# A change to a kernel

A Trainium2 kernel in raw Bass. Each change is traced through the code before it is run; then its result is given, and at the end why.

## The inputs

From the reference program:

~~~python
kernel_name = 'mk_adaln_d1_jaxref_r4_52f4b9'
_drawn_inputs = setup_inputs
def setup_inputs(seed: int=0):
    np.random.seed(seed)
    _w = jnp.asarray
    def _L0_attn_setup():
        import jax, jax.numpy as jnp
        import numpy as np
        EPS = 1e-15
        HEAD_DIM = 32
        PAD_VAL = 1.0
        key = jax.random.key(seed)
        k1, k2, k3, k4 = jax.random.split(key, 4)
        B, N, C = (2, 1024, 512)
        s = 1.0 / np.sqrt(C).astype(np.float32)
        x = jax.random.normal(k1, (B, N, C), jnp.float32)
        w_qkv = jax.random.normal(k2, (3 * C, C), jnp.float32) * s
        w_proj = jax.random.normal(k3, (C, C), jnp.float32) * s
        b_proj = jax.random.normal(k4, (C,), jnp.float32) * 0.01
        return {'x': x, 'w_qkv': w_qkv, 'w_proj': w_proj, 'b_proj': b_proj}
    _L0_attn_in = _L0_attn_setup()
    def _L0_ffn_setup():
        import jax, jax.numpy as jnp
        import numpy as np
        TOP_K = 2
        key = jax.random.key(seed)
        ks = jax.random.split(key, 4)
        G, S, F, E, H = (4, 512, 512, 8, 512)
        return {'x': jax.random.normal(ks[0], (G, S, F), dtype=jnp.float32), 'router_logits': jax.random.normal(ks[1], (F, E), dtype=jnp.float32) * 0.02, 'gating_einsum': jax.random.normal(ks[2], (E, 2, H, F), dtype=jnp.float32) * 0.02, 'linear': jax.random.normal(ks[3], (E, H, F), dtype=jnp.float32) * 0.02, 'per_expert_scale': jnp.ones((E,), dtype=jnp.float32), 'router_scale': jnp.ones((F,), dtype=jnp.float32)}
    _L0_ffn_in = _L0_ffn_setup()
    _L0_c = _w((lambda *s: np.random.randn(*s).astype(np.float32) * 0.05)(2, 512))
    _L0_wmod = _w((lambda *s: np.random.randn(*s).astype(np.float32) * 0.05)(512, 6 * 512) * 512 ** (-0.5))
    _d = {'L0_attn_x': _L0_attn_in['x'], 'L0_attn_w_qkv': _L0_attn_in['w_qkv'], 'L0_attn_w_proj': _L0_attn_in['w_proj'], 'L0_attn_b_proj': _L0_attn_in['b_proj'], 'L0_ffn_router_logits': _L0_ffn_in['router_logits'], 'L0_ffn_gating_einsum': _L0_ffn_in['gating_einsum'], 'L0_ffn_linear': _L0_ffn_in['linear'], 'L0_ffn_per_expert_scale': _L0_ffn_in['per_expert_scale'], 'L0_ffn_router_scale': _L0_ffn_in['router_scale'], 'L0_c': _L0_c, 'L0_wmod': _L0_wmod}
    _x0 = _d['L0_attn_x']
    _d['L0_attn_x'] = jax.random.normal(jax.random.fold_in(jax.random.key(seed), 1), (2, 4096, 512), dtype=_x0.dtype)
    del _x0
    return _d
def setup_inputs(seed=0):
    import zlib
    import numpy as np
    out = dict(_drawn_inputs(seed))
    spreads = {'L0_ffn_per_expert_scale': (1.0, 0.6), 'L0_ffn_router_scale': (1.0, 0.6)}
    factors = {'L0_attn_w_qkv': 8.0,
     'L0_attn_w_proj': 7.993,
     'L0_attn_b_proj': 8.0,
     'L0_ffn_router_logits': 6.807,
     'L0_ffn_gating_einsum': 5.853,
     'L0_ffn_linear': 5.858,
     'L0_c': 4.628,
     'L0_wmod': 4.646}
    for name, (base, spread) in spreads.items():
        noise = np.random.default_rng([zlib.crc32(name.encode()), seed]).standard_normal(out[name].shape)
        drawn = base * np.exp(spread * noise) if base else spread * noise
        out[name] = jnp.asarray(drawn.astype(out[name].dtype))
    for name, factor in factors.items():
        out[name] = (out[name] * factor).astype(out[name].dtype)
    return out
~~~

## The kernel

This version passes the check below. Parts that the changes do not touch are left out, as marked.

~~~python
from contextlib import ExitStack
import numpy as np
import concourse.bass as bass
from concourse import mybir
F32 = mybir.dt.float32
F32R = mybir.dt.float32r
BF16 = mybir.dt.bfloat16
I32 = mybir.dt.int32
U32 = mybir.dt.uint32
ALU = mybir.AluOpType
ACT = mybir.ActivationFunctionType
AX = mybir.AxisListType
P = 128
B, S, C = 2, 4096, 512
E, H = 8, 512
HEAD = 32
BLK = 32
NT = B * S
FC = C // P
GT = 512
TPG = GT // P
NG = NT // GT
GPB = NG // B
# ... lines 24 to 28 left out
EW = FC * 2 * H + (H // P) * C
# ... lines 30 to 34 left out
PER_PIECE = QW // UNIT
NBLK = P // BLK
CAP = NT + P
ROW = 528
W_AT, TOK_AT = C, C + E
META = 12
ITEMS = (2 * NT + E * (P - 1)) // P
# ... lines 42 to 50 left out
def at_least(eng, sem, value):
    if isinstance(value, int) and value <= 0:
        return
    eng.wait_ge(sem, value)
class Steps:
    def __init__(self, eng, sem, each):
        self.eng, self.sem, self.each = eng, sem, each
    def begin(self, turn, missing=0):
        self.base, self.n, self.at = turn * self.each - missing, 0, {}
# ... lines 60 to 63 left out
    def after(self, name, wait=at_least):
        wait(self.eng, self.sem, self.base + self.at[name])
    def settle(self, wait=at_least):
        wait(self.eng, self.sem, self.base + self.n)
    def end(self, missing=0):
        assert self.n == self.each - missing, (self.n, self.each)
def build(nc, x, c_t, wmod, wqkv, wproj, b_proj, r_w, r_scale, pes, moe_w, out):
# ... lines 71 to 76 stand in the diff
    def sb(stack, name, shape, dt, side=None):
        return stack.enter_context(nc.sbuf_tensor(name, shape, dt, side=side) if side else nc.sbuf_tensor(name, shape, dt))
    def sem(name):
        return keep.enter_context(nc.semaphore(name))
    bank = [keep.enter_context(nc.psum_tensor(f"bank{i}", [P, 512], F32)) for i in range(8)]
    ident = sb(keep, "ident", [P, P], F32)
    before = sb(keep, "before", [P, P], BF16)
    ones = sb(keep, "ones", [P, P], BF16)
    headmask = sb(keep, "headmask", [P, P], F32)
# ... lines 86 to 92 stand in the diff
    wproj_f = sb(keep, "wproj_f", [P, FC, C], F32)
    ones_f = sb(keep, "ones_f", [P, P], F32)
    k_sum = sb(keep, "k_sum", [P, C], F32)
    kv = sb(keep, "kv", [P, B, C], F32)
    ksums = sb(keep, "ksums", [P, B, FC, BLK], F32)
    rw = sb(keep, "rw", [P, FC, BLK], F32)
    rscale = sb(keep, "rscale", [P, FC], F32)
    pes_bc = sb(keep, "pes_bc", [P, E], F32)
    next_row = sb(keep, "next_row", [P, E], F32)
# ... lines 102 to 108 stand in the diff
    z_lo = sb(ph1, "z_lo", [P, TPG, C], F32R)
    zk = sb(ph1, "zk", [P, FC, C], F32)
    z_hl = [z_hi, z_lo]
    assert TPG == FC
    wq = [sb(ph1, f"wq_{k}", [P, 2 * FC * C], F32R) for k in ("hi", "lo")]
    raw = sb(ph1, "raw", [P, 2, QW], F32)
    sp_hl = [sb(ph1, f"split_{k}", [P, QW], F32R) for k in ("hi", "lo")]
    xg = sb(ph1, "xg", [P, TPG, C], F32)
    hf = [sb(ph1, f"hf{i}", [P, FC, P], F32) for i in range(2)]
    h_t = [[sb(ph1, f"h_t{i}_{k}", [P, FC, GT], F32R) for k in ("hi", "lo")] for i in range(2)]
# ... lines 119 to 124 stand in the diff
    mod_cols = [modbc_flat[:, m * C:(m + 1) * C] for m in range(2)]
# ... lines 126 to 132 stand in the diff
    lnv = sb(ph1, "lnv", [P, TPG], F32)
    y0 = sb(ph1, "y0", [P, TPG], F32)
    nt1 = sb(ph1, "nt1", [P, TPG], F32)
    nt2 = sb(ph1, "nt2", [P, TPG], F32)
    ph1.close()
    kvp = [sb(ph2, f"kvp_{k}", [P, B, FC, C], F32R) for k in ("hi", "lo")]
    def tile2(name, dt=F32R):
        return sb(ph2, name, [P, FC, GT], dt)
    on = [[tile2("on0_hi"), tile2("on0_lo")]]
    qb = [tile2(f"qb{i}", F32) for i in range(2)]
    xb = [sb(ph2, "xb0", [P, TPG, C], F32)]
    on.append([tile2("on1_hi"), tile2("on1_lo")])
# ... lines 145 to 152 stand in the diff
    rec = sb(ph2, "rec", [P, GT], F32)
    onf = [sb(ph2, f"onf{i}", [P, GT], F32) for i in range(HG)]
    x1 = sb(ph2, "x1", [P, TPG, C], F32)
    lnt = [sb(ph2, f"lnt{i}", [P, C], F32) for i in range(2)]
    rows = [sb(ph2, f"rows{i}", [P, TPG, ROW], F32) for i in range(2)]
    kvp_f = [[rows[b][:, t, 0:C] for t in range(TPG)] for b in range(B)]
    h2t = sb(ph2, "h2t", [P, TPG, C], F32)
    sq_out = sb(ph2, "sq_out", [P, C], F32)
    lg_t = sb(ph2, "lg_t", [P, GT], F32)
    ss = sb(ph2, "ss", [P, TPG], F32)
    off_out = sb(ph2, "off_out", [P, C], F32)
    sum2, off2, mean2 = (sb(ph2, f"rows_{i}", [P, TPG], F32) for i in ("sum", "off", "mean"))
    ve2, ln2, y2, na2, rstd2 = (sb(ph2, f"ln2_{i}", [P, TPG], F32) for i in range(5))
    ve3, ln3, y3, na3, rs3 = (sb(ph2, f"rms_{i}", [P, TPG], F32) for i in range(5))
    lg, mx, dl, ex, em, wts, pos = (sb(ph2, f"route_{i}", [P, TPG, E], F32) for i in range(7))
    oh = sb(ph2, "oh", [P, 2, TPG, E], F32)
    chosen = sb(ph2, "chosen", [P, 2, TPG, E], F32)
    ix = sb(ph2, "ix", [P, TPG, E], U32)
    mkb = sb(ph2, "mkb", [P, TPG, E], BF16)
    rn, rrn = (sb(ph2, f"sum_{i}", [P, TPG], F32) for i in range(2))
    dest = [sb(ph2, f"dest{i}", [P, 2, TPG], U32) for i in range(2)]
# ... lines 174 to 179 stand in the diff
    x_t = [sb(ph3, f"x_t_{k}", [P, C], F32R) for k in ("hi", "lo")]
    act_t = [sb(ph3, f"act_t_{k}", [P, H], F32R) for k in ("hi", "lo")]
    gact = sb(ph3, "gact", [P, H], F32)
# ... lines 183 to 192 left out
    def f32(ap):
        return ap.bitcast(F32)
    T_B, QK_B, ZK_B = bank[0:2], bank[2:4], bank[4:8]
# ... lines 196 to 205 left out
    s_qst, s_wst, s_zst = sem("q_stored"), sem("split_stored"), sem("zero_stored")
    s_passed = sem("waits_passed")
    s_id, s_vset, s_cexp, s_silu, s_modpe, s_modrow, s_colpe, s_col = (
# ... lines 209 to 214 stand in the diff
    s_q, s_qe = sem("q_done"), sem("q_taken")
    s_k, s_ke, s_klo, s_ksum1 = sem("k_done"), sem("k_taken"), sem("k_lo_ready"), sem("k_added")
    s_zhi, s_zlo, s_zk, s_zka = sem("z_hi_ready"), sem("z_lo_ready"), sem("zk_done"), sem("zk_added")
# ... lines 218 to 220 left out
        sem("prep_step"), sem("kv_ready"), sem("kv_done"), sem("kvp_done"),
        sem("kvp_ready"), sem("kvp_hi_ready"), sem("kvp_lo_ready"), sem("sel_ready"))
    s_q2, s_x2, s_x1st = sem("q_back"), sem("x_back"), sem("x1_stored")
# ... lines 224 to 230 stand in the diff
    s_var3, s_seed3, s_aln3, s_ex, s_dl = sem("rms_ready"), sem("rms_seed"), sem("scalar_rms_step"), sem("exp_ready"), sem("logits_less_max")
    s_mk, s_rank, s_ranku = sem("mask_ready"), sem("rank_done"), sem("rank_taken")
    s_rowm, s_free, s_dest = sem("row_numbers"), sem("rows_cleared"), sem("dest_ready")
# ... lines 234 to 244 left out
    def wait_apart(eng, sem, value):
        at_least(eng, sem, value)
        if not isinstance(value, int):
            eng.sem_inc(s_passed, 1)
    def group_rows(t, g):
        return t[bass.ds(g * GT, GT), :].rearrange("(t p) c -> p t c", p=P)
    def has(g, ahead):
        return not isinstance(g, int) or g + ahead < NG
    def run_groups1(eng, group1, between=None):
        for g in range(3):
            group1(g, g % 2, 0)
            if between:
                between(g)
        with eng.Fori(1, GPB // 2 - 1) as j:
            group1(2 * j + 1, 1, 0)
            group1(2 * j + 2, 0, 0)
        group1(GPB - 1, 1, 0)
        group1(GPB, 0, 1)
        with eng.Fori(GPB // 2, NG // 2 - 2) as j:
            group1(2 * j + 1, 1, 1)
# ... lines 265 to 270 stand in the diff
        return isinstance(g, int) and g == GPB
    def run_groups2(eng, group2, before_last=None):
        for g in range(NG):
            if before_last and g == NG - 1:
                before_last()
            group2(g, g % 2)
    def run_items(eng, item, ring=RING):
        for i in range(1, ring + 2):
            item(i, i % ring)
        with eng.Fori(1, (ITEMS - 3) // ring) as j:
            for u in range(ring):
                item(ring * j + 2 + u, (2 + u) % ring)
        for i in range((ITEMS - 3) // ring * ring + 2, ITEMS):
            item(i, i % ring)
    def rows_back(i):
        return 16 * (NBLK + 1) * ((i // DEPTH if isinstance(i, int) else i >> 3) + 1)
    assert DEPTH == 8
    def batch_of(g):
        return g // GPB
    def phase1_over(eng):
        eng.wait_ge(s_zk, TPG * NG)
        eng.wait_ge(s_ksum1, TPG * NG)
# ... lines 293 to 298 stand in the diff
        eng.wait_ge(s_x1st, 16 * NG)
        eng.wait_ge(s_zst, 32)
        eng.wait_ge(s_it, ITEM_STEPS)
    ITEM_STEPS = 5 + E - 1 + 11
    block = keep.enter_context(nc.Block())
    @block.sync
    def _(sp):
# ... lines 306 to 320 left out
        def load_x1(g):
            sp.wait_ge(s_T, TPG * g)
            sp.wait_ge(s_zlo, TPG * g)
            sp.dma_start(xg[:, :, :], group_rows(x, g)).then_inc(s_x, 16)
        load_x1(1)
        def load_expert_raw(g, s, odd):
# ... lines 327 to 330 left out
            first = (2 * odd + s) * PER_PIECE
            for kind in range(3):
# ... lines 333 to 335 left out
                f, n, at = chunks[0] % FC, len(chunks), (chunks[0] - first) * UNIT
                for b in range(NBLK):
                    unit = 2 * FC + b if kind == 2 else 2 * b + kind
# ... lines 339 to 347 left out
            load_expert_raw(0, s, 0)
        for b in range(B):
            sp.dma_start(gab[:, b, :], b_proj.partition_broadcast(P)).then_inc(s_const, 16)
# ... lines 351 to 366 stand in the diff
            sp.wait_ge(s_qe, FC * (g + 1))
            sp.dma_start(qd[bass.ds(g * P, P), :], qf[par][:, :, :].rearrange("p f t -> p (f t)")).then_inc(s_qst, 16)
        def other_weights(g):
# ... lines 370 to 373 left out
        run_groups1(sp, group1, between=other_weights)
        phase1_over(sp)
        def load_q(g, par):
            wait_apart(sp, s_q2, 16 * g)
            wait_apart(sp, s_on, HG * (g - 1))
# ... lines 379 to 385 stand in the diff
        load_x(1, 1)
        sp.wait_ge(s_padi, 1)
        sp.dma_start(out[NT:NT + P, :], padrow[:, 0:C]).then_inc(s_zst, 16)
        sp.wait_ge(s_padi, 2)
        sp.dma_start(xs[E * CAP:E * CAP + P, :], padrow[:, :]).then_inc(s_zst, 16)
        def group2(g, par):
# ... lines 392 to 394 left out
            sp.wait_ge(s_x1, TPG * (g + 1))
            sp.dma_start(group_rows(out, g), x1[:, :, :]).then_inc(s_x1st, 16)
# ... lines 397 to 409 left out
        def early_weights():
            sp.wait_ge(s_on, HG * NG)
            for n in GATE_UP:
                sp.wait_ge(s_x1, TPG * (NG - 1) + n)
                load_weights(0, 0, n)
        run_groups2(sp, group2, before_last=early_weights)
# ... lines 416 to 418 left out
        for e in range(E):
            r = sp.value_load(pad_to[0:1, e:e + 1], min_val=0, max_val=E * CAP)
            sp.dma_start(xs[bass.ds(r, P), :], padrow[:, :]).then_inc(s_pad, 16)
        phase2_over(sp)
        sp.wait_ge(s_pad, 16 * E)
        def load_rows(i, at):
# ... lines 425 to 428 left out
            for b in range(NBLK):
                sp.dma_start(xrow[at][b * BLK:(b + 1) * BLK, :].rearrange("i (a n) -> i a n", a=NBLK),
                             xs[bass.ds(r, P), b * P:(b + 1) * P].rearrange("(a i) n -> i a n", a=NBLK)).then_inc(s_xr[at], 16)
# ... lines 432 to 472 left out
        sp.wait_ge(s_add, 16 * ITEMS)
    @block.gpsimd
    def _(pool):
        pool.memset(silu_c[:, :, :], 0.0).then_inc(s_silu0, 1)
        pool.memset(ident[:, :], 0.0).then_inc(s_id, 1)
        pool.memset(before[:, :], 1.0).then_inc(s_id, 1)
        pool.memset(ones[:, :], 1.0).then_inc(s_id, 1)
        pool.memset(headmask[:, :], 1.0).then_inc(s_id, 1)
        pool.memset(rw[:, :, E:], 0.0).then_inc(s_id, 1)
        pool.wait_ge(s_id, 5)
        pool.affine_select(out=ident[:, :], in_=ident[:, :], compare_op=ALU.not_equal, fill=1.0, base=0,
                           pattern=[[-1, P]], channel_multiplier=1).then_inc(s_id, 1)
        pool.affine_select(out=before[:, :], in_=before[:, :], compare_op=ALU.is_gt, fill=0.0, base=0,
                           pattern=[[1, P]], channel_multiplier=-1).then_inc(s_id, 1)
        blocks = headmask[:, :].rearrange("p (a n) -> p a n", n=HEAD)
        pool.affine_select(out=blocks, in_=blocks, compare_op=ALU.is_ge, fill=0.0, base=0,
                           pattern=[[-HEAD, P // HEAD], [0, HEAD]], channel_multiplier=1).then_inc(s_id, 1)
        pool.wait_ge(s_id, 8)
        pool.affine_select(out=blocks, in_=blocks, compare_op=ALU.is_ge, fill=0.0, base=HEAD - 1,
                           pattern=[[HEAD, P // HEAD], [0, HEAD]], channel_multiplier=-1).then_inc(s_id, 1)
        pool.iota(iota_e[:, :], [[1, E]], base=0, channel_multiplier=0, allow_small_or_imprecise_dtypes=True).then_inc(s_id, 1)
# ... lines 494 to 500 stand in the diff
        for j in range(NBLK):
            pool.wait_ge(s_addf, 1 + j)
            pool.affine_select(out=add_f[:, :], in_=add_f[:, :], compare_op=ALU.not_equal, fill=1.0, base=-j * BLK,
                               pattern=[[-1, E]], channel_multiplier=1).then_inc(s_addf, 1)
        def low_expert(g, s):
            pool.wait_ge(s_hi, FC + 2 * g + s + 1)
            pool.tensor_tensor(sp_hl[1][:, :], raw[:, s, :], f32(sp_hl[0][:, :]), ALU.subtract).then_inc(s_elo, 1)
        def low_z(g, t):
            pool.wait_ge(s_zhi, TPG * g + t + 1)
            pool.tensor_tensor(z_hl[1][:, t, :], xg[:, t, :], f32(z_hl[0][:, t, :]), ALU.subtract).then_inc(s_zlo, 1)
        def low_k(g, t):
            pool.wait_ge(s_ke, TPG * g + t + 1)
            pool.tensor_tensor(k_hl[t % 2][1][:, :], k_f[t % 2][:, :], f32(k_hl[t % 2][0][:, :]), ALU.subtract).then_inc(s_klo, 1)
        def add_k(g, t):
            if isinstance(g, int) and g % GPB == 0 and t == 0:
                if g:
                    pool.wait_ge(s_ksb, g // GPB)
                pool.tensor_copy(k_sum[:, :], k_f[t % 2][:, :]).then_inc(s_ksum1, 1)
            else:
                pool.wait_ge(s_ksum1, TPG * g + t)
                pool.tensor_tensor(k_sum[:, :], k_sum[:, :], k_f[t % 2][:, :], ALU.add).then_inc(s_ksum1, 1)
# ... lines 522 to 540 left out
        def mod_rows(g):
            if g == 0:
                pool.wait_ge(s_modrow, 5)
                for k, of in enumerate((mod_held, mod_all, mod_more, mod_held)):
                    pool.dma_start(mod_d[:, k * C:(k + 1) * C], of[k * BLK:k * BLK + B, :]).then_inc(s_modst, 16)
            elif g == 1:
                pool.wait_ge(s_modst, 16 * 4)
                for b in range(B):
                    pool.dma_start(modbc[:, b, :, :].rearrange("p m n -> p (m n)"), mod_d[b, :].partition_broadcast(P)).then_inc(s_modbc, 16)
            else:
                pool.wait_ge(s_modbc, 16 * B)
                pool.wait_ge(s_const, 16 * 5)
                for b in range(B):
                    pool.tensor_tensor(gab[:, b, :], modbc[:, b, 0, :], gab[:, b, :], ALU.mult).then_inc(s_gab, 1)
        for t in range(TPG):
            low_z(0, t)
        run_groups1(pool, group1, between=mod_rows)
        phase1_over(pool)
        for i in range(2):
            pool.memset(rows[i][:, :, C:], 0.0).then_inc(s_free, 1)
        pool.memset(den_eps[:, :], DEN_EPS).then_inc(s_sel, 1)
# ... lines 562 to 567 stand in the diff
            pool.wait_ge(s_onhi, HG * g + j + 1)
            pool.tensor_tensor(on[par][1][:, j, :], onf[j][:, :], f32(on[par][0][:, j, :]), ALU.subtract).then_inc(s_onlo, 1)
        spread_from = less_sel[:, :].rearrange("p (a n) -> p a n", n=HEAD)
        for j in range(NBLK):
            pool.wait_ge(s_sel, 3 + j)
            pool.affine_select(out=spread_from, in_=spread_from, compare_op=ALU.not_equal, fill=-1.0, base=-j * BLK,
                               pattern=[[-COPIES, P // HEAD], [0, HEAD]], channel_multiplier=1).then_inc(s_sel, 1)
        def number_rows(g, par):
# ... lines 576 to 579 left out
            pool.tensor_scalar(tok_no[:, :], tok_no[:, :], float(GT), None, ALU.add).then_inc(s_rowm, 1)
# ... lines 581 to 598 left out
        def item(i, at):
            pool.wait_ge(s_or, i + 1)
            wait_apart(pool, s_add, 16 * i)
            pool.indirect_dma_start(out=out, out_offset=bass.IndirectOffsetOnAxis(cur_tok[at][:, 0:1], 0), in_=orow[at % 2][:, :],
                                    in_offset=None, compute_op=ALU.add).then_inc(s_add, 16)
        item(0, 0)
        run_items(pool, item, DEPTH)
        pool.wait_ge(s_add, 16 * ITEMS)
    @block.scalar
    def _(act):
        act.preload_act_table_set("natural_log_exp_and_others")
        act.wait_ge(s_c, 16)
        act.activation(c_exp[:, :], c_sb[:, :], ACT.Exp, scale=-1.0).then_inc(s_cexp, 1)
        def split_hi(loads, half, dst, width=QW):
            act.wait_ge(s_raw[half], 16 * loads)
            act.activation(dst, raw[:, half, 0:width], ACT.Copy).then_inc(s_hi, 1)
# ... lines 615 to 618 left out
        def seed1(g):
# ... lines 620 to 623 left out
            act.activation(y0[:, :], lnv[:, :], ACT.Exp, scale=-0.5).then_inc(s_seed, 1)
            aln.end()
        def hi1(g, t, par):
            act.wait_ge(s_hf, TPG * g + t + 1)
            act.activation(h_t[par][0][:, :, t * P:(t + 1) * P], hf[t % 2][:, :, :], ACT.Copy).then_inc(s_hhi, 1)
        def high_z(g, t):
            act.wait_ge(s_z, TPG * g + t + 1)
            at_least(act, s_zk, TPG * (g - 1) + t + 1)
            act.activation(z_hl[0][:, t, :], xg[:, t, :], ACT.Copy).then_inc(s_zhi, 1)
# ... lines 633 to 646 left out
        def sa_sums(b, bc, tile):
            act.wait_ge(s_ksb, b + 1)
            for f in range(FC):
                at = f * B + b
                act.activation(tile[:, f, :], bc[:, :], ACT.Copy, scale=modcol[:, at:at + 1]).then_inc(s_saks, 1)
# ... lines 652 to 695 left out
        def kvp_hi(b, parts):
            for a in parts:
                act.wait_ge(s_mf, HG * b + a + 1)
                act.activation(kvp[0][:, b, a, :], kvp_f[b][a], ACT.Copy).then_inc(s_mhi, 1)
        def den_out(g):
# ... lines 701 to 707 left out
            act.activation(rec0[:, :], rec0[:, :], ACT.Exp, scale=-1.0).then_inc(s_rec0, 1)
            aden.end()
        def on_hi(g, par, j):
            act.wait_ge(s_on, HG * g + j + 1)
            at_least(act, s_y, TPG * (g - 1))
            act.activation(on[par][0][:, j, :], onf[j][:, :], ACT.Copy).then_inc(s_onhi, 1)
        def off_squared(g, t):
            act.wait_ge(s_x1, TPG * g + t + 1)
# ... lines 716 to 718 left out
        def seed2(g, half):
# ... lines 720 to 724 left out
            act.activation(y2[:, h], ln2[:, h], ACT.Exp, scale=-0.5).then_inc(s_seed2, 1)
# ... lines 726 to 732 left out
        def h2t_copy(g, t):
            act.wait_ge(s_h2t, TPG * g + t + 1)
            act.activation(h2t[:, t, :], H2_B[t % 2][:, :], ACT.Copy).then_inc(s_h2te, 1)
        def logits_out(g):
            act.wait_ge(s_lgp, g + 1)
            at_least(act, s_lg, g)
            act.activation(lg_t[:, :], D_B[:, :], ACT.Copy).then_inc(s_lgt, 1)
        def rms_seed(g):
# ... lines 741 to 744 left out
            act.activation(y3[:, :], ln3[:, :], ACT.Exp, scale=-0.5).then_inc(s_seed3, 1)
# ... lines 746 to 749 left out
        def group2(g, par):
# ... lines 751 to 782 left out
                h2t_copy(g, 0)
                h2t_copy(g, 1)
            square(g, 2, par)
# ... lines 786 to 793 stand in the diff
        on_hi(0, 0, 1)
        den_out(1)
        on_hi(0, 0, 2)
# ... lines 797 to 799 left out
        for t in range(2, TPG):
            h2t_copy(NG - 1, t)
        rms_seed(NG - 1)
        logits_out(NG - 1)
        exps(NG - 1)
        phase2_over(act)
        act.preload_act_table(ACT.Gelu_apprx_tanh)
        def x_hi(i, at):
            act.wait_ge(s_xt, i + 1)
            at_least(act, s_u, i)
            act.activation(x_t[0][:, :], XT_B[at % 2][:, :], ACT.Copy).then_inc(s_xthi, 1)
# ... lines 811 to 814 left out
        def store_act(i, at):
            wait_apart(act, s_ar, 16 * NBLK * (i - RING + 1))
# ... lines 817 to 819 left out
        def act_back(i, at):
# ... lines 821 to 823 left out
            for b in range(NBLK):
                act.dma_start(arow[at % 2][b * BLK:(b + 1) * BLK, :].rearrange("i (a n) -> i a n", a=NBLK),
                              ad[at * P:(at + 1) * P, b * P:(b + 1) * P].rearrange("(a i) n -> i a n", a=NBLK)).then_inc(s_ar, 16)
        def act_hi(i):
            act.wait_ge(s_ht, i + 1)
            at_least(act, s_o, i)
            act.activation(act_t[0][:, :], HT_B[:, :], ACT.Copy).then_inc(s_hthi, 1)
        def gb_rows(i, at):
            act.wait_ge(s_cur, 2 * (i + 1))
            at_least(act, s_or, i)
            act.activation(gb0[:, :], modbc[:, 0, 3, :], ACT.Copy, scale=in_b0[at % RING][:, 0:1]).then_inc(s_gb0, 1)
# ... lines 835 to 851 left out
        for i in range(ITEMS - LAG, ITEMS):
            act_hi(i)
            if i == ITEMS - LAG:
                act_back(ITEMS - 1, ITEMS - 1)
            gb_rows(i, i)
    @block.vector
    def _(dve):
        tt, ts, stt = dve.tensor_tensor, dve.tensor_scalar, dve.scalar_tensor_tensor
# ... lines 860 to 863 left out
        setup.did(ts(c_exp[:, :], c_exp[:, :], 1.0, None, ALU.add))
        setup.settle()
        setup.did(dve.reciprocal(c_exp[:, :], c_exp[:, :]))
        setup.settle()
# ... lines 868 to 874 stand in the diff
                dve.wait_ge(s_x, 16 * g)
            for t in range(TPG):
                if first:
                    dve.wait_ge(s_x0[t], 16)
                lns.did(dve.bn_stats(st[:, t, :], xg[:, t, :]))
            lns.settle(wait_apart)
            for t in range(TPG):
# ... lines 882 to 887 stand in the diff
                ts(xg[:, t, :], xg[:, t, :], mv[:, t, 0:1], nt2[:, t:t + 1], ALU.subtract, ALU.mult).then_inc(s_z, 1)
            lns.end()
        def newton(steps, y, v, a, res):
            steps.did(tt(a, y, y, ALU.mult))
# ... lines 892 to 894 left out
            steps.did(stt(res, a, 1.5, y, ALU.add, ALU.mult))
            steps.settle()
        def h_of(g, t, b):
            dve.wait_ge(s_T, TPG * g + t + 1)
            at_least(dve, s_hlo, TPG * g + t - 1)
            for f in range(FC):
                at = f * B + b
                last = ts(hf[t % 2][:, f, :], T_OF[not isinstance(g, int) or g > 0][t][:, f * P:(f + 1) * P], modcol[:, FC * B + at:FC * B + at + 1],
                          modcol[:, at:at + 1], ALU.mult, ALU.add)
            last.then_inc(s_hf, 1)
        def low_h(g, t, par):
            dve.wait_ge(s_hhi, TPG * g + t + 1)
            dve.wait_ge(s_hf, TPG * g + t + 1)
            tt(h_t[par][1][:, :, t * P:(t + 1) * P], hf[t % 2][:, :, :], f32(h_t[par][0][:, :, t * P:(t + 1) * P]), ALU.subtract).then_inc(s_hlo, 1)
# ... lines 909 to 911 left out
        def mod_rows_of():
# ... lines 913 to 915 left out
            ts(mod_more[2 * BLK:3 * BLK, :], mod_all[2 * BLK:3 * BLK, :], 1.0, None, ALU.add).then_inc(s_modrow, 1)
# ... lines 917 to 923 left out
        def kq_lo(f):
# ... lines 925 to 927 left out
            tt(wq[1][:, cols], raw[:, f % 2, 0:KQW], f32(wq[0][:, cols]), ALU.subtract).then_inc(s_lo, 1)
# ... lines 929 to 933 left out
        dve.tensor_copy(modcol[:, 0:FC * B], ZK_B[0][:, 0:FC * B]).then_inc(s_col, 1)
        ts(modcol[:, FC * B:], ZK_B[0][:, FC * B:2 * FC * B], 1.0, None, ALU.add).then_inc(s_col, 1)
# ... lines 936 to 945 left out
        def add_zk(g):
            dve.wait_ge(s_zk, TPG * (g + 1))
            first = isinstance(g, int) and g % GPB == 0
# ... lines 949 to 956 left out
        def keep_ksums(b, cols):
            dve.wait_ge(s_ksb, b + 1)
            tt(ksums[:, b, :, :], headmask[:, 0:P:P // BLK].unsqueeze(1).to_broadcast([P, FC, BLK]),
               cols[:, 0:FC].unsqueeze(2).to_broadcast([P, FC, BLK]), ALU.mult).then_inc(s_prep, 1)
        def hk_of(b, tile):
            dve.wait_ge(s_zka, GPB * (b + 1))
            for f in range(FC):
                at = FC * B + f * B + b
                dve.wait_ge(s_saks, FC * b + f + 1)
                stt(zk[:, f, :], zk[:, f, :], modcol[:, at:at + 1], tile[:, f, :], ALU.mult, ALU.add).then_inc(s_hk, 1)
        def keep_kv(b, src):
            dve.wait_ge(s_kvt, b + 1)
            tt(kv[:, b, :].rearrange("p (a n) -> p a n", a=HG), src[:, :].rearrange("p (a n) -> p a n", a=HG),
               headmask[:, :].unsqueeze(1).to_broadcast([P, HG, P]), ALU.mult).then_inc(s_kvm, 1)
# ... lines 971 to 984 stand in the diff
                keep_kv(0, ZK_B[2])
            if not more:
                for s in range(2):
                    dve.wait_ge(s_hi, FC + 2 * g + s + 1)
                    tt(sp_hl[1][:, :], raw[:, s, :], f32(sp_hl[0][:, :]), ALU.subtract).then_inc(s_elo, 1)
# ... lines 990 to 995 stand in the diff
        run_groups1(dve, group1)
        phase1_over(dve)
        dve.wait_ge(s_const, 16 * 5)
        rst = Steps(dve, s_dene, 1)
        def recip(g):
            rst.begin(g)
            dve.wait_ge(s_rec0, g + 1)
            rst.did(stt(den[:, :], D_B[:, :], DEN_EPS, rec0[:, :], ALU.add, ALU.mult))
            rst.settle()
            at_least(dve, s_rb, HG * g)
            stt(rec[:, :], den[:, :], 2.0, rec0[:, :], ALU.subtract, ALU.mult).then_inc(s_rec, 1)
            rst.end()
        def divide(g, par, j):
            dve.wait_ge(s_rb, HG * g + j + 1)
            at_least(dve, s_onlo, HG * (g - 1) + j + 1)
            tt(onf[j][:, :], RB_B[j % 2][:, :], qb[par][:, j, :], ALU.mult).then_inc(s_on, 1)
        def kvp_of(b, a):
            dve.wait_ge(s_mp, HG * b + a + 1)
            tt(kvp_f[b][a], M_B[b][a][:, :], modbc[:, b, 0, :], ALU.mult).then_inc(s_mf, 1)
        def kvp_lo(b):
            for a in range(HG):
                dve.wait_ge(s_mhi, HG * b + a + 1)
                tt(kvp[1][:, b, a, :], kvp_f[b][a], f32(kvp[0][:, b, a, :]), ALU.subtract).then_inc(s_mlo, 1)
# ... lines 1019 to 1024 left out
        def residual(g, t, par):
            dve.wait_ge(s_y, TPG * g + t + 1)
            dve.wait_ge(s_x2, 16 * (g + 1))
            if t == 0:
                at_least(dve, s_x1st, 16 * g)
            stt(x1[:, t, :], Y_B[t % 2][:, :], 1.0, xb[par][:, t, :], ALU.mult, ALU.add, accum_out=sum2[:, t:t + 1]).then_inc(s_x1, 1)
        def halves(half):
            return slice(2 * half, 2 * half + 2)
        def mean(g, half):
            h = halves(half)
            dve.wait_ge(s_x1, TPG * g + 2 * half + 2)
# ... lines 1036 to 1059 left out
        def normed(g, t, par):
# ... lines 1061 to 1064 left out
            stt(rows[par][:, t, 0:C], lnt[t % 2][:, :], rstd2[:, t:t + 1], mod_row_of(g, 1), ALU.mult, ALU.add).then_inc(s_h2, 1)
        def rms_var(g):
            dve.wait_ge(s_sq, TPG * (g + 1))
            ts(ve3[:, :], ss[:, :], 1.0 / C, RMS_EPS, ALU.mult, ALU.add).then_inc(s_var3, 1)
# ... lines 1069 to 1087 left out
        def less_max():
            turn.after("largest")
            tt(dl[:, :, :], lg[:, :, :], mx[:, :, 0:1].to_broadcast([P, TPG, E]), ALU.subtract).then_inc(s_dl, 1)
# ... lines 1091 to 1098 left out
        def mask():
            turn.after("one_hot")
            tt(mkb[:, :, :], oh[:, 0, :, :], oh[:, 1, :, :], ALU.add).then_inc(s_mk, 1)
# ... lines 1102 to 1125 left out
        def next_places():
            turn.after("places")
            tt(next_row[:, :], next_row[:, :], R_B[:, 2 * TPG * E:2 * TPG * E + E], ALU.add).then_inc(s_ranku, 1)
# ... lines 1129 to 1131 left out
        def destinations(par):
            turn.after("chosen")
            with nc.allow_low_precision("row numbers under 2 ** 24, whole in both types"):
                dve.tensor_reduce(dest[par][:, :, :], chosen[:, :, :, :], AX.X, ALU.add).then_inc(s_dest, 1)
# ... lines 1136 to 1147 left out
        def group2(g, par):
# ... lines 1149 to 1212 left out
            normed(g, 2, par)
            normed(g, 3, par)
            if not router:
# ... lines 1216 to 1224 stand in the diff
        kvp_lo(0)
        recip(0)
        def low_on(j):
            dve.wait_ge(s_onhi, j + 1)
            tt(on[0][1][:, j, :], onf[j][:, :], f32(on[0][0][:, j, :]), ALU.subtract).then_inc(s_onlo, 1)
# ... lines 1230 to 1254 left out
        dve.wait_ge(s_ranku, NG)
        dve.wait_ge(s_padi, 2)
        ts(pad_to[:, :], next_row[:, :], lane[:, 0:1], None, ALU.add).then_inc(s_padi, 1)
# ... lines 1258 to 1281 left out
        def turn_x(i, at):
            dve.wait_ge(s_xr[at], rows_back(i))
            at_least(dve, s_xtlo, i - 1)
            dve.transpose(XT_B[at % 2][:, :].rearrange("c (f a i) -> c a f i", f=FC, a=NBLK),
                          xrow[at][:, :].rearrange("i (a f c) -> i a f c", a=NBLK, f=FC)).then_inc(s_xt, 1)
        def x_lo(i, at):
            dve.wait_ge(s_xthi, i + 1)
            at_least(dve, s_u, i)
            tt(x_t[1][:, :], XT_B[at % 2][:, :], f32(x_t[0][:, :]), ALU.subtract).then_inc(s_xtlo, 1)
        def glu(i, at):
# ... lines 1292 to 1294 left out
            tt(hact[at % 2][:, :], U_B[:, :], gact[:, :], ALU.mult).then_inc(s_h, 1)
        def turn_act(i, at):
            dve.wait_ge(s_ar, 16 * NBLK * (i + 1))
            at_least(dve, s_htlo, i)
            dve.transpose(HT_B[:, :].rearrange("c (f a i) -> c a f i", f=FC, a=NBLK),
                          arow[at % 2][:, :].rearrange("i (a f c) -> i a f c", a=NBLK, f=FC)).then_inc(s_ht, 1)
        def act_lo(i):
            dve.wait_ge(s_hthi, i + 1)
            tt(act_t[1][:, :], HT_B[:, :], f32(act_t[0][:, :]), ALU.subtract).then_inc(s_htlo, 1)
# ... lines 1304 to 1355 left out
    def _(pe):
        mm = pe.matmul
# ... lines 1358 to 1377 left out
        def turn(g, t):
            first = isinstance(g, int) and g == 0
# ... lines 1380 to 1388 left out
        pe.wait_ge(s_id, 6)
        turn(0, 0)
        mod_part(1)
        pe.wait_ge(s_addf, 1 + NBLK)
# ... lines 1393 to 1397 left out
        def product(dst, parts, n, stationary, moving, first=True, between=None):
# ... lines 1399 to 1414 left out
        def q_product(g, j, par):
            dst = QK_B if has(g, 1) else T_B
# ... lines 1417 to 1435 left out
        def key_sums(b, bc, cols):
            pe.wait_ge(s_ksum1, TPG * GPB * (b + 1))
# ... lines 1438 to 1441 left out
        def values_keys(b, dst):
            pe.wait_ge(s_hk, FC * (b + 1))
            pe.wait_ge(s_vp, 32)
            for a in range(HG):
                cols = slice(a * P, (a + 1) * P)
                for f in range(FC):
                    last = mm(dst[:, cols], wv_f[:, f, cols], zk[:, f, cols], start=(f == 0), stop=(f == FC - 1))
            last.then_inc(s_kvt, 1)
        def group1(g, par, b):
            if not has(g, 1):
# ... lines 1452 to 1457 left out
                    q_product(g, t + 2, par)
                zk_product(g, 2)
# ... lines 1460 to 1466 stand in the diff
            k_product(g, 1, par)
            if ends_batch(g):
# ... lines 1469 to 1473 left out
            if isinstance(g, int) and g == 0:
# ... lines 1475 to 1479 left out
            if isinstance(g, int) and g == 0:
# ... lines 1481 to 1499 left out
        def spread(g, j):
            pe.wait_ge(s_rec, g + 1)
            if g == 0:
                pe.wait_ge(s_sel, 3 + NBLK)
            at_least(pe, s_on, HG * g + j - 1)
            heads = slice(j * BLK, (j + 1) * BLK)
            mm(RB_B[j % 2][:, :], less_sel[heads, :], rec[heads, :], start=True, stop=True).then_inc(s_rb, 1)
        def project_sums(b, a):
# ... lines 1508 to 1510 left out
            mm(M_B[b][a][:, :], kv[:, b, a * P:(a + 1) * P], wproj_f[:, a, :], start=True, stop=True).then_inc(s_mp, 1)
        for a in range(HG):
            project_sums(0, a)
        pe.wait_ge(s_zka, NG)
# ... lines 1515 to 1520 left out
        def rank(g):
            pe.wait_ge(s_mk, g + 1)
            for t in range(TPG):
                dst = R_B[:, (TPG + t) * E:(TPG + t + 1) * E]
                for s in range(t):
                    mm(dst, ones[:, :], mkb[:, s, :], start=(s == 0), stop=False)
                mm(dst, before[:, :], mkb[:, t, :], start=(t == 0), stop=True)
            for t in range(TPG):
                last = mm(R_B[:, 2 * TPG * E:2 * TPG * E + E], ones[:, :], mkb[:, t, :], start=(t == 0), stop=(t == TPG - 1))
            last.then_inc(s_rank, 1)
        def project(g, par, t, between=None):
# ... lines 1532 to 1544 stand in the diff
            for f in range(FC):
                last = pe.transpose(H2_B[t % 2][:, f * P:(f + 1) * P], rows[par][:, t, f * P:(f + 1) * P], ident[:, :])
            last.then_inc(s_h2t, 1)
        def logits_of(g, a, b):
            pe.wait_ge(s_h2te, TPG * g + b)
            if a == 0:
                pe.wait_ge(s_dene, min(g + 3, NG))
            for f in range(FC):
                last = mm(D_B[f * BLK:(f + 1) * BLK, a * P:b * P], rw[:, f, :], h2t[:, a:b, f * P:(f + 1) * P], start=True, stop=True)
# ... lines 1554 to 1562 left out
        def group2(g, par):
            before_it = g > 0
            project(g, par, 0)
            if g == 1:
                pe.wait_ge(s_mf, B * HG)
# ... lines 1568 to 1609 left out
        logits_of(NG - 1, half, TPG).then_inc(s_lgp, 1)
# ... lines 1611 to 1615 left out
        def weights(e, at):
            base = pe.snap((e & 1) * (2 * EW), min_val=0, max_val=2 * EW)
# ... lines 1618 to 1673 left out
~~~

## The check

Each version is built for the chip and then run in the instruction-level simulator with its race detector on. The run must end, and the outputs must be finite and agree with the reference within bounds. A version can fail by a data race, a semaphore race, a deadlock, NaN or inf, wrong values, a read of memory that it has not written, or a refusal by the build. The simulator fills memory that was never written with NaN and refuses most reads of bytes that still belong to an earlier tile.

## Change 1, to the kernel above

~~~diff
--- before.py
+++ after.py
@@ -71,6 +71,7 @@
     qd = nc.dram_tensor("q_rows", (NG * P, FC * GT), F32, kind="Internal").ap()
     wd = nc.dram_tensor("expert_split", (E * QPE * P, 2 * QW), F32, kind="Internal").ap()
     mod_d = nc.dram_tensor("mod_rows", (B, 4 * C), F32, kind="Internal").ap()
+    xd = nc.dram_tensor("x_bias_rows", (NT, C), F32, kind="Internal").ap()
     xs = nc.dram_tensor("expert_rows", (E * CAP + P, ROW), F32, kind="Internal").ap()
     ad = nc.dram_tensor("act_rows", (RING * P, H), F32, kind="Internal").ap()
     keep, ph1, ph2, ph3 = ExitStack(), ExitStack(), ExitStack(), ExitStack()
@@ -86,7 +87,6 @@
     iota_e = sb(keep, "iota_e", [P, E], F32)
     list_at = sb(keep, "list_at", [P, E], F32)
     lane = sb(keep, "lane", [P, 1], F32)
-    item_no = sb(keep, "item_no", [P, ITEMS], F32)
     modcol = sb(keep, "modcol", [P, 2 * FC * B], F32)
     modbc = sb(keep, "modbc", [P, B, 4, C], F32)
     gab = sb(keep, "gab", [P, B, C], F32)
@@ -102,7 +102,6 @@
     tok_no = sb(keep, "tok_no", [P, TPG], F32)
     tables = sb(keep, "tables", [P, 3, ITEMS], I32)
     add_f = sb(keep, "add_f", [P, E], F32)
-    padrow = sb(keep, "padrow", [P, ROW], F32)
     pad_to = sb(keep, "pad_to", [P, E], U32)
     z_hi = sb(ph1, "z_hi", [P, TPG, C], F32R)
     wv_f = sb(ph1, "wv_f", [P, FC, C], F32)
@@ -119,6 +118,7 @@
     k_f = [sb(ph1, f"k_f{i}", [P, C], F32) for i in range(2)]
     k_hl = [[sb(ph1, f"k{i}_{k}", [P, C], F32R) for k in ("hi", "lo")] for i in range(2)]
     qf = [sb(ph1, f"qf{i}", [P, FC, GT], F32) for i in range(2)]
+    xe = sb(ph1, "xe", [P, TPG, C], F32)
     sa_ks = qf[0]
     mod_stage = [wv_f, wproj_f, wv_f, wproj_f, qf[0], qf[1]]
     modbc_flat = modbc[:, :, :, :].rearrange("p b m n -> p (b m n)")
@@ -126,7 +126,7 @@
     mod_all, mod_sign, mod_size, mod_held, mod_more = (modbc_flat[:, m * C:(m + 1) * C] for m in range(2, 7))
     c_sb = sb(ph1, "c_sb", [P, FC * B], F32)
     c_exp = sb(ph1, "c_exp", [P, FC * B], F32)
-    silu_c = sb(ph1, "silu_c", [P, FC, NBLK * 8], F32)
+    silu_c = xe[:, 0:FC, 0:NBLK * 8]
     st = sb(ph1, "st", [P, TPG, 6], F32)
     mv = sb(ph1, "mv", [P, TPG, 2], F32)
     ve = sb(ph1, "ve", [P, TPG], F32)
@@ -145,8 +145,6 @@
     xb.append(sb(ph2, "xb1", [P, TPG, C], F32))
     den_eps = sb(ph2, "den_eps", [P, 1], F32)
     ln_eps = sb(ph2, "ln_eps", [P, 1], F32)
-    part_r = sb(ph2, "part_r", [P, P], F32R)
-    bias_r = sb(ph2, "bias_r", [P, B, C], F32R)
     less_sel = sb(ph2, "less_sel", [P, P], F32)
     den = sb(ph2, "den", [P, GT], F32)
     rec0 = sb(ph2, "rec0", [P, GT], F32)
@@ -174,6 +172,8 @@
     cnt, ntl, cend = (sb(ph2, f"cnt_{i}", [P, E], F32) for i in range(3))
     cnti = sb(ph2, "cnti", [P, E], I32)
     ntli = sb(ph2, "ntli", [P, E], I32)
+    padrow = sb(ph2, "padrow", [P, ROW], F32)
+    item_no = sb(ph2, "item_no", [P, ITEMS], F32)
     it_e, it_r, it_t, it_k = (sb(ph2, f"it_{i}", [P, ITEMS], F32) for i in range(4))
     ph2.close()
     xrow = [sb(ph3, f"xrow{i}", [P, C], F32) for i in range(DEPTH - 2)]
@@ -209,6 +209,7 @@
         sem("ident_ready"), sem("vector_setup"), sem("c_exp_ready"), sem("silu_ready"), sem("mod_product"),
         sem("mod_row_ready"), sem("mod_col_turned"), sem("mod_col_ready"))
     s_gab = sem("gab_ready")
+    s_xe, s_xea, s_xes = sem("x_again_loaded"), sem("x_bias_added"), sem("x_bias_stored")
     s_hi, s_lo, s_elo = sem("split_hi"), sem("qkv_split_lo"), sem("expert_split_lo")
     s_var, s_seed, s_z, s_ln = sem("var_ready"), sem("rstd_seed"), sem("z_ready"), sem("ln1_step")
     s_T, s_hf, s_hhi, s_hlo = sem("z_turned"), sem("h_ready"), sem("h_hi_ready"), sem("h_lo_ready")
@@ -224,7 +225,7 @@
     s_den, s_aden, s_rec0, s_dene, s_rec, s_rb, s_on = (
         sem("den_done"), sem("scalar_den_step"), sem("recip_seed"), sem("den_times_seed"), sem("recip_ready"),
         sem("recip_spread"), sem("on_ready"))
-    s_onhi, s_onlo, s_y, s_bias, s_x1 = sem("on_hi_ready"), sem("on_lo_ready"), sem("proj_done"), sem("bias_ready"), sem("x1_ready")
+    s_onhi, s_onlo, s_y, s_x1 = sem("on_hi_ready"), sem("on_lo_ready"), sem("proj_done"), sem("x1_ready")
     s_step2, s_off, s_seed2, s_aln2 = sem("vector_step2"), sem("squared_offs_ready"), sem("rstd2_seed"), sem("scalar_ln2_step")
     s_h2, s_sq, s_h2t, s_h2te = sem("h2_ready"), sem("sq_ready"), sem("h2_turned"), sem("h2t_ready")
     s_lgp, s_lgt, s_lg = sem("logits_done"), sem("logits_taken"), sem("logits_turned")
@@ -265,6 +266,14 @@
             group1(2 * j + 2, 0, 1)
         for g in range(NG - 3, NG):
             group1(g, g % 2, 1)
+    def again_in(g, b):
+        if not isinstance(g, int):
+            return (g - 3,) if b == 0 else (g - 1,)
+        if g < 3:
+            return ()
+        if g <= GPB:
+            return (2 * g - 10, 2 * g - 9)
+        return (NG - 4, NG - 3) if g == NG - 3 else (g,)
     def batch_after(g, b):
         return (g + 1) // GPB if isinstance(g, int) else b
     def ends_batch(g):
@@ -293,6 +302,7 @@
         eng.wait_ge(s_qst, 16 * NG)
         eng.wait_ge(s_wst, 32 * E * QPE)
         eng.wait_ge(s_gab, B)
+        eng.wait_ge(s_xes, 16 * NG)
     def phase2_over(eng):
         for t in range(TPG):
             eng.wait_ge(s_scat[t], SCAT * NG)
@@ -351,16 +361,33 @@
         sp.dma_start(rw[:, :, 0:E], r_w.rearrange("p (f e) -> p f e", f=FC)).then_inc(s_const, 16)
         sp.dma_start(rscale[:, :], r_scale).then_inc(s_const, 16)
         sp.dma_start(pes_bc[:, :], pes.partition_broadcast(P)).then_inc(s_const, 16)
+        def load_again(e):
+            wait_apart(sp, s_xes, 16 * e)
+            sp.dma_start(xe[:, :, :], group_rows(x, e)).then_inc(s_xe, 16)
+        def store_bias(e):
+            sp.wait_ge(s_xea, TPG * (e + 1))
+            sp.dma_start(group_rows(xd, e), xe[:, :, :]).then_inc(s_xes, 16)
         def group1(g, par, b):
             last = not has(g, 1)
+            again = again_in(g, b)
             store_expert(g, 0)
             if not last:
                 load_expert_raw(g + 1, 0, 1 - par)
             if has(g, 2):
                 load_x1(g + 2)
+            for e in again[:1]:
+                store_bias(e)
+            for e in again[1:]:
+                load_again(e)
             if not last:
                 store_expert(g, 1)
                 load_expert_raw(g + 1, 1, 1 - par)
+            for e in again[1:]:
+                store_bias(e)
+            if isinstance(g, int) and g == 2:
+                sp.dma_start(xe[:, :, :], group_rows(x, 0)).then_inc(s_xe, 16)
+            elif again and not last:
+                load_again(again[-1] + 1)
             wait_apart(sp, s_qst, 16 * g)
             if last:
                 store_expert(g, 1)
@@ -379,7 +406,7 @@
             sp.dma_start(qb[par][:, :, :].rearrange("p f t -> p (f t)"), qd[bass.ds(g * P, P), :]).then_inc(s_q2, 16)
         def load_x(g, par):
             wait_apart(sp, s_x2, 16 * g)
-            sp.dma_start(xb[par][:, :, :], group_rows(x, g)).then_inc(s_x2, 16)
+            sp.dma_start(xb[par][:, :, :], group_rows(xd, g)).then_inc(s_x2, 16)
         load_q(0, 0)
         load_x(0, 0)
         load_q(1, 1)
@@ -494,7 +521,6 @@
         pool.iota(lane[:, :], [[1, 1]], base=0, channel_multiplier=1, allow_small_or_imprecise_dtypes=True).then_inc(s_id, 1)
         pool.iota(list_at[:, :], [[CAP, E]], base=0, channel_multiplier=0, allow_small_or_imprecise_dtypes=True).then_inc(s_id, 1)
         pool.iota(next_row[:, :], [[CAP, E]], base=0, channel_multiplier=0, allow_small_or_imprecise_dtypes=True).then_inc(s_id, 1)
-        pool.iota(item_no[:, :], [[1, ITEMS]], base=0, channel_multiplier=0, allow_small_or_imprecise_dtypes=True).then_inc(s_id, 1)
         pool.iota(tok_no[:, :], [[P, TPG]], base=0, channel_multiplier=1, allow_small_or_imprecise_dtypes=True).then_inc(s_id, 1)
         pool.memset(ones_f[:, :], 1.0).then_inc(s_id, 1)
         pool.memset(add_f[:, :], 0.0).then_inc(s_addf, 1)
@@ -562,6 +588,7 @@
         pool.memset(ln_eps[:, :], LN_EPS).then_inc(s_sel, 1)
         pool.memset(less_sel[:, :], 0.0).then_inc(s_sel, 1)
         pool.memset(padrow[:, :], 0.0).then_inc(s_padi, 1)
+        pool.iota(item_no[:, :], [[1, ITEMS]], base=0, channel_multiplier=0, allow_small_or_imprecise_dtypes=True).then_inc(s_free, 1)
         pool.wait_ge(s_padi, 1)
         pool.tensor_scalar(padrow[:, TOK_AT:TOK_AT + 1].bitcast(I32), lane[:, :], float(NT), None, ALU.add).then_inc(s_padi, 1)
         def low_on(g, par, j):
@@ -786,8 +813,6 @@
             square(g, 3, par)
             if not before_it:
                 kvp_hi(1, range(HG))
-        act.activation(part_r[:, :], ones_f[:, :], ACT.Copy, scale=2.0 / P).then_inc(s_bias, 1)
-        act.activation(bias_r[:, :, :], gab[:, :, :], ACT.Copy).then_inc(s_bias, 1)
         kvp_hi(0, range(HG))
         den_out(0)
         on_hi(0, 0, 0)
@@ -868,7 +893,12 @@
         dve.wait_ge(s_silu0, 1)
         tt(silu_c[:, :, 0:B], c_sb[:, :].rearrange("p (f b) -> p f b", b=B), c_exp[:, :].rearrange("p (f b) -> p f b", b=B), ALU.mult).then_inc(s_silu, 1)
         lns = Steps(dve, s_ln, 2 * TPG + 3)
-        def stats1(g):
+        def add_bias(e, b):
+            dve.wait_ge(s_xe, 16 * (e + 1))
+            dve.wait_ge(s_gab, B)
+            for t in range(TPG):
+                tt(xe[:, t, :], xe[:, t, :], gab[:, b, :], ALU.add).then_inc(s_xea, 1)
+        def stats1(g, again=(), b=0):
             lns.begin(g)
             first = isinstance(g, int) and g == 0
             if not first:
@@ -882,6 +912,8 @@
                 lns.did(dve.bn_aggr(mv[:, t, :], st[:, t, :]))
             lns.settle()
             ts(ve[:, :], mv[:, :, 1], LN_EPS, None, ALU.add).then_inc(s_var, 1)
+            for e in again[:1]:
+                add_bias(e, b)
             dve.wait_ge(s_seed, g + 1)
             newton(lns, y0[:, :], ve[:, :], nt1[:, :], nt2[:, :])
             for t in range(TPG):
@@ -971,14 +1003,18 @@
         def group1(g, par, b):
             more, b_after = has(g, 1), batch_after(g, b)
             if ends_batch(g):
-                dve.wait_ge(s_id, 16)
+                dve.wait_ge(s_id, 15)
                 keep_ksums(0, ZK_B[1])
                 hk_of(0, sa_ks)
             if isinstance(g, int) and g == 0:
                 kq_lo(2)
                 kq_lo(3)
+            again = again_in(g, b)
+            b_again = 0 if ends_batch(g) else b
             if more:
-                stats1(g + 1)
+                stats1(g + 1, again, b_again)
+            elif again:
+                add_bias(again[0], b_again)
             if isinstance(g, int) and g == 0:
                 mod_rows_of()
             if ends_batch(g):
@@ -990,6 +1026,8 @@
             for t in range(TPG):
                 if t == TPG - 1:
                     add_zk(g)
+                    for e in again[1:]:
+                        add_bias(e, b_again)
                 if more:
                     h_of(g + 1, t, b_after)
                     low_h(g + 1, t, 1 - par)
@@ -1216,9 +1254,7 @@
                 for a in range(1, HG):
                     kvp_of(1, a)
             turn.end(0 if router else ROUTE_STEPS)
-        dve.wait_ge(s_free, 2)
-        dve.wait_ge(s_bias, 2)
-        tt(bias_r[P // 2:, :, :], gab[P // 2:, :, :], f32(bias_r[P // 2:, :, :]), ALU.subtract).then_inc(s_bias, 1)
+        dve.wait_ge(s_free, 3)
         tt(rw[:, :, :], rw[:, :, :], rscale[:, :].unsqueeze(2).to_broadcast([P, FC, BLK]), ALU.mult).then_inc(s_prep, 1)
         for a in range(HG):
             kvp_of(0, a)
@@ -1460,7 +1496,7 @@
                 zk_product(g, 3)
                 return
             if ends_batch(g):
-                pe.wait_ge(s_id, 16)
+                pe.wait_ge(s_id, 15)
                 pe.wait_ge(s_zka, GPB)
                 key_sums(0, ZK_B[0], ZK_B[1])
             k_product(g, 0, par)
@@ -1532,13 +1568,10 @@
             b = batch_of(g)
             dst = Y_B[t % 2][:, :]
             at_least(pe, s_x1, TPG * g + t - 1)
-            if g == 0 and t == 0:
-                pe.wait_ge(s_bias, 3)
-            mm(dst, part_r[:, :], bias_r[:, b, :], start=True, stop=False)
             if t == 0:
                 pe.wait_ge(s_onlo, HG * (g + 1))
             product(dst, 3, FC, lambda a, f: on[par][a][:, f, t * P:(t + 1) * P],
-                    lambda k, f: kvp[k][:, b, f, :], first=False, between=between).then_inc(s_y, 1)
+                    lambda k, f: kvp[k][:, b, f, :], between=between).then_inc(s_y, 1)
         def turn_h2(g, par, t):
             pe.wait_ge(s_h2, TPG * g + t + 1)
             at_least(pe, s_h2te, TPG * g + t - 1)
~~~

### Trace

1. The hunks in order.
   - New DRAM `xd` (NT, C).
   - `item_no` and `padrow` leave `keep` and join `ph2`.
   - `xe` [P, TPG, C] joins `ph1`, and `silu_c` becomes a view of it.
   - `part_r` and `bias_r` are dropped from `ph2`.
   - Semaphores `s_xe`, `s_xea`, `s_xes` are added, and `s_bias` is dropped.
   - `again_in(g, b)` schedules groups, and `phase1_over` also waits for `s_xes` at 16*NG.
   - SP gains `load_again` and `store_bias`, and `load_x` reads `xd`.
   - The `item_no` iota moves after `phase1_over(pool)` and increments `s_free`.
   - ACT loses the two bias copies.
   - DVE gains `add_bias`, waits `s_id` 15 and `s_free` 3, and loses the `bias_r` subtract.
   - PE waits `s_id` 15, loses the bias matmul, and `product` uses its default `first`.

2. Space, phase 1. Keep in bytes:
   - ident, before, ones and headmask take 1536; iota_e, list_at, lane and modcol 132.
   - modbc takes 16384, gab 4096, wproj_f 8192, ones_f 512, k_sum 2048, kv 4096, ksums 1024, rw 512.
   - rscale, pes_bc, next_row and tok_no take 96; tables 1620 (ITEMS = 17400 // 128 = 135); add_f and pad_to 64. Sum 40312.

   `QW` is left out. Two pieces per group over 16 groups and E*QPE pieces give QPE = 4 and QW = 1536. Phase 1:
   - z_hi, wv_f, z_lo and zk take 32768; wq 32768; raw 12288; split 12288; xg 8192; hf 4096; h_t 32768; k_f 4096; k_hl 8192; qf 16384; xe 8192.
   - The small tiles take 272. Sum 172304.

   Total 212616 against 208 KiB = 212992, so 376 bytes remain. Rounding each tile to 32 bytes adds about 152 and still fits; a coarser rounding might not, and the Trainium skill does not say which applies. Without the two moves (2652 bytes) it would not fit. Phase 2 together with keep shrinks by 4608. It fits on the printed sizes.

3. Is every group loaded, biased and stored once? `run_groups1` gives g = 0, 1, 2, then 3..6 symbolic with b=0, then 7, 8, then 9..12 symbolic with b=1, then 13, 14, 15. `again_in` gives:
   - none for 0..2; g-3 = 0..3 for 3..6;
   - (4,5) for 7 and (6,7) for 8;
   - g-1 = 8..11 for 9..12;
   - (12,13) for 13, (14,) for 14, (15,) for 15.

   All sixteen appear once, in order. For g = 8, `b_again = 0 if ends_batch(g) else b` gives batch 0 for groups 6 and 7, and g = 9 gives batch 1 for group 8. `gab[:, b, :]` is the right row each time.

4. The SP loads. Group 0 is loaded at g = 2. At g = 3 SP stores 0, then `load_again(1)`. At g = 7 it stores 4, loads 5, stores 5, loads 6. At g = 8: store 6, load 7, store 7, load 8. At g = 13: store 12, load 13, store 13, load 14. At g = 14: store 14, load 15. At g = 15 it stores 15 and loads nothing. `s_xes` ends at 256, which is `16 * NG`.

5. Does `xe` race? Load e waits for `s_xes` at 16*e, so the earlier store has read its bytes. DVE waits `s_xe` at 16*(e+1), the full count. The store waits `s_xea` at 4*(e+1), each add carrying its own increment. Each DMA semaphore has a single transfer in flight, so the hazard that the Trainium skill's DMA page describes for two transfers sharing one semaphore is absent. The chain load, add, store, load also separates every wait from later increments.

6. `silu_c = xe[:, 0:FC, 0:NBLK * 8]`: could load 0 overwrite it while PE still reads? At g = 2 SP first runs `load_x1(4)`, which waits `s_T` at 16, the turns of groups 0..3. The modulation products come before group 0 or in its early part on PE, and the Trainium skill's TensorE page says matmuls complete in program order. So those reads have ended. The view that memset and multiply write keeps the same [P, 4, 32] shape with a row step of 512, and both use slices only.

7. Can DVE hang on `s_gab`? The first use is in `stats1(4, (0,))` during DVE group 3. Pool increments `s_gab` in `mod_rows(2)`, after its own group 2 and before group 3. Group 2 on Pool needs z of group 3, which DVE makes in group 2, and K of group 2, whose h DVE makes in group 1. `s_const` at 80 is five SP transfers issued before the loop. No cycle; Pool's own group body is left out.

8. Can the double groups hang? At g = 7, `stats1(8)` runs `add_bias(4)` before z of group 8. Load 4 went out at SP g = 6, so z proceeds. SP's `load_x1(9)` waits `s_T` at 36, which needs turn(8, 3) and not h_of(8, 3). Then `store_bias(4)` and `load_again(5)` follow. DVE's `add_bias(5)` sits at t = 3, before `h_of(8, 3)`.
   - DVE's next work needs turn(8, 3) itself, so turn(8, 3) cannot depend on it.
   - SP's `store_expert(7, 0)` comes ahead of load 5 and needs ACT's and Pool's first expert split. If that split followed hi1(8, 3) on ACT there would be a cycle; those ACT lines are left out, so this stays a small doubt.
   - `store_bias(5)` comes after `load_expert_raw(8, 1)` and before the q store of group 7. The earlier q stores have already been issued.

   At g = 8 and 13 the same order repeats.

9. `add_bias` inside `stats1` uses `tt(...)` without `lns.did`, so `lns.end()` still counts 2*TPG + 3. It stands after the `s_var` increment, so ACT's seed is not held back. Out and in0 are the same addresses in fp32; `tensor_tensor` has no 2-port mode, by the Trainium skill's VectorE page, so no half is overtaken.

10. `s_id`: 5 memsets, 3 selects, 1 select, iota_e, lane, list_at, next_row, tok_no, ones_f = 15. Both printed waits of 16 became 15.

11. `item_no` is written after `phase1_over(pool)`, and DVE's `dve.wait_ge(s_free, 3)` covers it along with the two row memsets. `padrow` is also first written after that point. Do its last reads escape phase 3? The pad DMAs are followed on SP by `sp.wait_ge(s_pad, 16 * E)` before its row loads. `turn_x` waits `s_xr`, so it is behind that wait. `phase2_over` lacks `s_pad` for other engines, but padrow starts at about offset 158760 of phase 2. The visible phase-3 tiles take 22528, and two experts of weights (98304) reach 120832. The remaining tiles are left out, and nothing printed reaches padrow early.

12. The arithmetic: the old matmul added (2/P)·64·(hi + lo) = gab, so x1 = x + gab + product. Now `xb` comes from `xd` = x + gab, read after `phase1_over(sp)` has waited for all stores. `product` with its default `first=True` now begins the bank's group; before, the bias matmul did that with `start=True`. The `s_bias` wait on PE is gone, but `pe.wait_ge(s_onlo, ...)` now precedes the first matmul. DVE's `kvp_lo(0)` and ACT's `kvp_hi(0, ...)` both stand ahead of the work that feeds `s_onlo`.

13. Weighing. No definite fault was found. The riskiest new access is the load of `xe` over `silu_c`, closed by `sp.wait_ge(s_T, TPG * g)` in `load_x1(4)`. The remaining doubts are the 376 bytes of slack and the ACT order in step 8. A pass is forecast.

Verdict before the run: it passes the check (chance of passing: 79 in 100).

### Result

The version passed the check. It also gave the right result on a Trainium2 chip.

## Why change 1 passed

A near version was refused by the build:

~~~text
AssertionError: ran out of SBUF while allocating tensor xe (dt.float32[128, 4, 512]); need 8192B, have 5952B (base=223392, top=229344)
  line 1704, in kernel: build(nc, out=out, **aps)
  line 123, in build: xe = sb(ph1, "xe", [P, TPG, C], F32)
  line 79, in sb: return stack.enter_context(nc.sbuf_tensor(name, shape, dt, side=side) if side else nc.sbuf_tensor(name, shape, dt))
~~~

From that version to this one (the hunks that bear on the fault; 4 others are left out):

~~~diff
--- before.py
+++ after.py
@@ -104,5 +103,4 @@
     tables = sb(keep, "tables", [P, 3, ITEMS], I32)
     add_f = sb(keep, "add_f", [P, E], F32)
-    padrow = sb(keep, "padrow", [P, ROW], F32)
     pad_to = sb(keep, "pad_to", [P, E], U32)
     z_hi = sb(ph1, "z_hi", [P, TPG, C], F32R)
@@ -129,5 +127,5 @@
     c_sb = sb(ph1, "c_sb", [P, FC * B], F32)
     c_exp = sb(ph1, "c_exp", [P, FC * B], F32)
-    silu_c = sb(ph1, "silu_c", [P, FC, NBLK * 8], F32)
+    silu_c = xe[:, 0:FC, 0:NBLK * 8]
     st = sb(ph1, "st", [P, TPG, 6], F32)
     mv = sb(ph1, "mv", [P, TPG, 2], F32)
@@ -175,4 +173,6 @@
     cnti = sb(ph2, "cnti", [P, E], I32)
     ntli = sb(ph2, "ntli", [P, E], I32)
+    padrow = sb(ph2, "padrow", [P, ROW], F32)
+    item_no = sb(ph2, "item_no", [P, ITEMS], F32)
     it_e, it_r, it_t, it_k = (sb(ph2, f"it_{i}", [P, ITEMS], F32) for i in range(4))
     ph2.close()
@@ -522,5 +522,4 @@
         pool.iota(list_at[:, :], [[CAP, E]], base=0, channel_multiplier=0, allow_small_or_imprecise_dtypes=True).then_inc(s_id, 1)
         pool.iota(next_row[:, :], [[CAP, E]], base=0, channel_multiplier=0, allow_small_or_imprecise_dtypes=True).then_inc(s_id, 1)
-        pool.iota(item_no[:, :], [[1, ITEMS]], base=0, channel_multiplier=0, allow_small_or_imprecise_dtypes=True).then_inc(s_id, 1)
         pool.iota(tok_no[:, :], [[P, TPG]], base=0, channel_multiplier=1, allow_small_or_imprecise_dtypes=True).then_inc(s_id, 1)
         pool.memset(ones_f[:, :], 1.0).then_inc(s_id, 1)
@@ -1004,5 +1004,5 @@
             more, b_after = has(g, 1), batch_after(g, b)
             if ends_batch(g):
-                dve.wait_ge(s_id, 16)
+                dve.wait_ge(s_id, 15)
                 keep_ksums(0, ZK_B[1])
                 hk_of(0, sa_ks)
~~~

The tight place is SBUF space in phase 1, where the new tile `xe = sb(ph1, "xe", [P, TPG, C], F32)` takes 8192 bytes per partition. In the near version, by the message, 229344 − 223392 = 5952 bytes were left at that line, so it was 2240 short.

That version still kept `item_no` (540 bytes) and `padrow` (2112) in `keep`. Moving both to `ph2` frees 2652 bytes, or 2656 if each tile is padded to 32. Padding to 32 is an inference: the printed base and remainder are multiples of 32. Then 8608 bytes are left at `xe`, and 416 after it.

The small tiles `c_sb` to `nt2` need 272 bytes, or 352 padded, which leaves 64. A separate `silu_c` of 512 would not fit, so `silu_c = xe[:, 0:FC, 0:NBLK * 8]` is needed as well. The moves alone with a separate `silu_c` were not run.

The overlay is safe because the first load into `xe` comes at SP's group 2, after `load_x1(4)` has waited for `s_T` at 16. The moved `item_no` is written after `phase1_over(pool)` and covered by `dve.wait_ge(s_free, 3)`; the `s_id` waits fell to 15 with it. The deciding rule, that keep and phase 1 must fit under `top`, comes from the message.

The trace in hindsight. The forecast was right. Step 2 decided it: it added up the space and said that without the two moves the kernel would not fit.

Its margin is false: "so 376 bytes remain", or 224 after its own 152 of rounding. From the message, 8608 − 8192 − 352 = 64 bytes remain with 32-byte padding. Step 2 also did not say that the 512 bytes of `silu_c` had to go.

The pass settles the doubt over coarser rounding, and the ACT order that step 8 left open, for the simulated run. Step 6 rested on left-out lines for the place of the modulation products on PE, step 2 for `QW`, and step 11 for the remaining phase-3 tiles.

To carry over. When a change adds a large tile to a phase that is nearly full, add up what `keep` and that phase hold. For each tile moved or overlaid to make room, find the wait between the old bytes' last read and the new first write.
